# A change to a kernel

A Trainium2 kernel in Tile. Each change is traced through the code before it is run; then its result is given, and at the end why.

## The reference

~~~python
import numpy as np
import jax
import jax.numpy as jnp
def _softmax(x, axis=-1):
    return jax.nn.softmax(x, axis=axis)
def _gelu(x):
    return jax.nn.gelu(x, approximate=True)
def _silu(x):
    return jax.nn.silu(x)
def _sigmoid(x):
    return jax.nn.sigmoid(x)
def _layernorm(x, axis=-1, eps=1e-5):
    m = jnp.mean(x, axis=axis, keepdims=True)
    v = jnp.var(x, axis=axis, keepdims=True)
    return (x - m) / jnp.sqrt(v + eps)
def _scatter_add(tgt, idx, src, axis=0):
    return tgt.at[idx].add(src)
def _segment_sum(src, seg, n):
    return jax.ops.segment_sum(src, seg, n)
kernel_name = 'mk_conv_seq_d1_conv_nchw512_10f044'
def setup_inputs(seed: int = 0):
    np.random.seed(seed)
    _w = jnp.asarray
    def _rec_inputs():
        import jax
        import jax.numpy as jnp
        _gk = jax.random.key(seed)
        x = 7.22e-05 + 1 * jax.random.normal(jax.random.fold_in(_gk, 1), (16, 512, 32, 32), jnp.float32)
        return x
    x = _rec_inputs()
    def _L0_conv_setup():
        import jax, jax.numpy as jnp
        import numpy as np
        NUM_HEADS = 4
        NUM_GROUPS = 8
        EPS = 1e-05
        key = jax.random.key(seed)
        ks = jax.random.split(key, 4)
        b, c, h, w = (16, 512, 32, 32)
        x = jax.random.normal(ks[0], (b, c, h, w), dtype=jnp.float32)
        norm_gamma = jnp.ones((c,), dtype=jnp.float32)
        norm_beta = jnp.zeros((c,), dtype=jnp.float32)
        qkv_w = jax.random.normal(ks[1], (3 * c, c), dtype=jnp.float32) * c ** (-0.5)
        qkv_b = jnp.zeros((3 * c,), dtype=jnp.float32)
        proj_w = jax.random.normal(ks[2], (c, c), dtype=jnp.float32) * c ** (-0.5)
        proj_b = jnp.zeros((c,), dtype=jnp.float32)
        return {'x': x, 'norm_gamma': norm_gamma, 'norm_beta': norm_beta, 'qkv_w': qkv_w, 'qkv_b': qkv_b, 'proj_w': proj_w, 'proj_b': proj_b}
    _L0_conv_all = _L0_conv_setup()
    _L0_conv_in = {k: v for k, v in _L0_conv_all.items() if k in ('norm_gamma', 'norm_beta', 'qkv_w', 'qkv_b', 'proj_w', 'proj_b', )}
    del _L0_conv_all
    return {
        "x": x,
        "L0_conv_norm_gamma": _L0_conv_in["norm_gamma"],
        "L0_conv_norm_beta": _L0_conv_in["norm_beta"],
        "L0_conv_qkv_w": _L0_conv_in["qkv_w"],
        "L0_conv_qkv_b": _L0_conv_in["qkv_b"],
        "L0_conv_proj_w": _L0_conv_in["proj_w"],
        "L0_conv_proj_b": _L0_conv_in["proj_b"],
    }
def reference(x, L0_conv_norm_gamma, L0_conv_norm_beta, L0_conv_qkv_w, L0_conv_qkv_b, L0_conv_proj_w, L0_conv_proj_b):
    import jax
    import jax.numpy as jnp
    def _L0_conv_ref(x, norm_gamma, norm_beta, qkv_w, qkv_b, proj_w, proj_b):
        import jax, jax.numpy as jnp
        import numpy as np
        NUM_HEADS = 4
        NUM_GROUPS = 8
        EPS = 1e-05
        b, c, h, w = x.shape
        nh = NUM_HEADS
        dh = c // nh
        n = h * w
        xg = x.reshape(b, NUM_GROUPS, -1)
        mu = jnp.mean(xg, axis=-1, keepdims=True)
        var = jnp.var(xg, axis=-1, keepdims=True)
        xn = ((xg - mu) * jax.lax.rsqrt(var + EPS)).reshape(b, c, h, w)
        xn = xn * norm_gamma[:, None, None] + norm_beta[:, None, None]
        qkv = jnp.einsum('oc,bchw->bohw', qkv_w, xn) + qkv_b[:, None, None]
        q, k, v = jnp.split(qkv, 3, axis=1)
        def to_heads(t):
            return t.reshape(b, nh, dh, n).transpose(0, 1, 3, 2)
        q, k, v = (to_heads(q), to_heads(k), to_heads(v))
        scale = dh ** (-0.5)
        attn = jax.nn.softmax(jnp.einsum('bhnd,bhmd->bhnm', q, k) * scale, axis=-1)
        out = jnp.einsum('bhnm,bhmd->bhnd', attn, v)
        out = out.transpose(0, 1, 3, 2).reshape(b, c, h, w)
        out = jnp.einsum('oc,bchw->bohw', proj_w, out) + proj_b[:, None, None]
        return x + out
    def _gn(v, G=32, eps=1e-5):
        B_, C_, H_, W_ = v.shape
        g = v.reshape(B_, G, C_ // G, H_, W_)
        m = jnp.mean(g, axis=(2, 3, 4), keepdims=True)
        s = jnp.var(g, axis=(2, 3, 4), keepdims=True)
        return ((g - m) / jnp.sqrt(s + eps)).reshape(v.shape)
    def _ln_c(v, eps=1e-6):
        m = jnp.mean(v, axis=1, keepdims=True)
        s = jnp.var(v, axis=1, keepdims=True)
        return (v - m) / jnp.sqrt(s + eps)
    def _ln_t(v, eps=1e-5):
        m = jnp.mean(v, axis=-1, keepdims=True)
        s = jnp.var(v, axis=-1, keepdims=True)
        return (v - m) / jnp.sqrt(s + eps)
    def _to_tokens(v):
        B_, C_, H_, W_ = v.shape
        return v.reshape(B_, C_, H_ * W_).transpose(0, 2, 1)
    def _from_tokens(t, like):
        B_, C_, H_, W_ = like.shape
        return t.transpose(0, 2, 1).reshape(B_, C_, H_, W_)
    x = _L0_conv_ref(x, L0_conv_norm_gamma, L0_conv_norm_beta, L0_conv_qkv_w, L0_conv_qkv_b, L0_conv_proj_w, L0_conv_proj_b)
    return x
~~~

## The kernel

This version passes the check below. Parts that the changes do not touch are left out, as marked.

~~~python
import math
from contextlib import ExitStack, nullcontext
import concourse.bass as bass
import concourse.tile as tile
from concourse import mybir
from concourse.bass import ds, ts
from concourse.masks import make_identity
from concourse._compat import with_exitstack
F32 = mybir.dt.float32
I32 = mybir.dt.int32
AF = mybir.ActivationFunctionType
ALU = mybir.AluOpType
AX = mybir.AxisListType
P = 128
HEADS = 4
# ... lines 16 to 21 left out
class Norm:
# ... lines 23 to 27 left out
    def chunk(self, mv, x, c):
        for step in self.chunk_steps(mv, x, c):
            step()
# ... lines 31 to 38 left out
    def group(self, mv, first=0):
        for step in self.group_steps(mv, first):
            step()
        return self.result
    def group_steps(self, mv, first=0, sign=1.0):
# ... lines 44 to 69 left out
    def shift(self, mu, sc, first=0):
# ... lines 71 to 84 left out
def attention_block(
    ctx: ExitStack,
    tc: tile.TileContext,
    x: bass.AP,
    gamma: bass.AP,
    beta: bass.AP,
    qkv_wT: bass.AP,
    qk_b: bass.AP,
    v_b: bass.AP,
    proj_wT: bass.AP,
    proj_b: bass.AP,
    out: bass.AP,
):
    nc = tc.nc
    B, C, N = x.shape
    NCC = C // P
    NH2 = N // HALF
    NB = N // P
    GC = C // GROUPS
    SCALE = 1.0 / math.sqrt(C // HEADS)
    assert C // HEADS == P and P % GC == 0 and GC % 32 == 0 and NCC == 4 and NH2 == 2
    dims = (B, C, N, NCC, NH2, NB, GC, SCALE)
    const = ctx.enter_context(tc.tile_pool(name="const", bufs=1))
    avg = const.tile([P, P], F32, name="avg")
    neghalf = const.tile([P, NCC], F32, name="neghalf")
    gamma_sb = const.tile([P, NCC], F32, name="gamma_sb")
    beta_sb = const.tile([P, NCC], F32, name="beta_sb")
    qkb_sb = const.tile([P, 2 * NCC], F32, name="qkb_sb")
    vb_sb = const.tile([P, NCC], F32, name="vb_sb")
    projb_sb = const.tile([P, NCC], F32, name="projb_sb")
    flag = const.tile([1, 1], I32, name="flag")
    consts = (avg, neghalf, gamma_sb, beta_sb, qkb_sb, vb_sb, projb_sb)
    sources = (gamma, beta, qkv_wT, qk_b, v_b, proj_wT, proj_b)
    with ExitStack() as fast:
        fast_path(fast, tc, x, sources, out, consts, flag, dims)
    redo = nc.values_load(flag[0:1, 0:1], min_val=0, max_val=1,
                          skip_runtime_bounds_check_because="a comparison's result: 0 or 1")
    with tc.If(redo > 0, label="redo"):
        with ExitStack() as general:
            general_path(general, tc, x, sources, out, consts, dims)
FACTORS = {
    1: ("a11", "b11"), 2: ("a12", "b21"), 3: ("s4", "b22"), 4: ("a22", "t4"),
    5: ("s1", "t1"), 6: ("s2", "t2"), 7: ("s3", "t3"),
}
SLOTS = {
    "a11": (0, 0), "a12": (0, 1), "s1": (0, 2), "s2": (0, 3),
    "a21": (1, 0), "s3": (1, 0), "a22": (1, 1), "s4": (1, 2),
}
PARTS = (4, 3)
KC = 2
Q = 256
OUTER = ((1, 5), (2, 6), (7, 4), (3,))
ORDER = (1, 2, 6, 5, 7, 4, 3)
THIRDS = ((7, 8), (5, 2), (3, 4), (0, 1), (11, 6), (13, 10), (9,), (14, 12))
W3 = 342
S3 = (0, 341, 682)
H3 = W3 // 2
RAW_B = {7: (0, 2), 8: (1, 0), 10: (1, 1), 13: (0, 1)}
RAW_A = {3: (1, 0), 4: (2, 1), 5: (2, 0), 9: (0, 1)}
FORMS_B = {
    1: ((5, "+", (0, 0), (0, 2)), (2, "+", (0, 2), (1, 0))),
    2: ((3, "-", (0, 0), (1, 0)), (4, "+", (1, 0), (1, 2))),
    3: ((0, "-", (1, 1), (1, 2)), (1, "-", 3, (0, 1))),
    4: ((11, "+", (0, 2), 0), (6, "-", (0, 2), (1, 2))),
    6: ((9, "+", 1, (1, 1)),),
    7: ((14, "-", (0, 0), (0, 1)), (12, "-", (0, 1), 11)),
}
FORMS_A = (
    (8, "+", (1, 0), (1, 1)), (2, "-", 8, (2, 1)), (7, "-", 2, (2, 0)),
    (13, "+", (0, 0), (1, 0)), (11, "-", 13, 7), (10, "+", (0, 1), (1, 1)),
    (0, "+", 10, 11), (6, "-", (2, 1), (1, 1)), (12, "+", (0, 0), (2, 0)),
    (14, "+", (0, 0), (0, 1)), (1, "-", (1, 0), (0, 1)),
)
PLACES = (
    (0, (0, 2)), (1, (0, 1)), (2, (0, 1)), (1, (0, 2)), (0, (1, 2)), (2, (0, 2)),
    (1, (1,)), (1, (0, 2)),
)
BIASED = {0: "-q-v", 2: "v", 3: "v", 5: "k+v", 12: "k-v", 14: "q+v"}
BIASED_PROJ = {2: 0, 3: 0, 7: 1}
# ... lines 164 to 170 stand in the diff
FIRST_UNITS = (
    1, 0, 1, 1, 1, 2, 1, 2, 2, 1, 1, 2, 3, 2, 3, 3, 2, 2, 3, 4, 3, 4, 4, 3, 3, 4, 4, 4, 4,
)
def fast_path(ctx, tc, x, sources, out, consts, flag, dims):
    nc = tc.nc
    B, C, N, NCC, NH2, NB, GC, SCALE = dims
    gamma, beta, qkv_wT, qk_b, v_b, proj_wT, proj_b = sources
    avg, neghalf, gamma_sb, beta_sb, qkb_sb, vb_sb, projb_sb = consts
    HC = C // 2
    PAIRS = HEADS // 2
    DRAM, PSUM = bass.MemoryType.DRAM, bass.MemoryType.PSUM
    one = ctx.enter_context(tc.tile_pool(name="one", bufs=1))
    wpool = ctx.enter_context(tc.tile_pool(name="w", bufs=2))
    xpool = ctx.enter_context(tc.tile_pool(name="x", bufs=1))
    tpool = ctx.enter_context(tc.tile_pool(name="t", bufs=1))
    rpool = ctx.enter_context(tc.tile_pool(name="r", bufs=1))
    qkpool = ctx.enter_context(tc.tile_pool(name="qk", bufs=PAIRS))
    vpool = ctx.enter_context(tc.tile_pool(name="v", bufs=3))
    opool = ctx.enter_context(tc.tile_pool(name="o", bufs=HEADS + 2))
    ppool = ctx.enter_context(tc.tile_pool(name="p", bufs=3))
    lpool = ctx.enter_context(tc.tile_pool(name="l", bufs=1))
    upool = ctx.enter_context(tc.tile_pool(name="u", bufs=2))
    ypool = ctx.enter_context(tc.tile_pool(name="y", bufs=2))
    gn = ctx.enter_context(tc.tile_pool(name="gn", bufs=2))
    dpool = ctx.enter_context(tc.tile_pool(name="rows", bufs=4, space=DRAM))
    kept = ctx.enter_context(tc.tile_pool(name="kept", bufs=1, space=DRAM))
    ps_s = ctx.enter_context(tc.tile_pool(name="ps_s", bufs=2, space=PSUM))
    ps_o = ctx.enter_context(tc.tile_pool(name="ps_o", bufs=1, space=PSUM))
    ps_a = ctx.enter_context(tc.tile_pool(name="ps_a", bufs=2, space=PSUM))
    opening_banks = ExitStack()
    banks = {"first": opening_banks.enter_context(
        tc.tile_pool(name="ps_y", bufs=2, space=PSUM)
    )}
    def other_banks():
        opening_banks.close()
        banks["own"] = ctx.enter_context(tc.tile_pool(name="ps_z", bufs=1, space=PSUM))
    spans = one.tile([BLK, B * HEADS], F32, name="spans")
    ones = one.tile([BLK, 1], F32, name="ones")
    table = one.tile([P, 2, BLK], F32, name="table")
    xs, xb, vs, qs, ks, os_, ob = {}, {}, {}, {}, {}, {}, {}
    mvs, scaled, xw, qw = {}, {}, {}, {}
    old = min(OLD, B)
    every_x = xpool.tile([P, NCC * N], F32, tag="x", name="x")
    def load_x(b, chunks=range(NCC)):
        for c in chunks:
            if b not in xw:
                xw[b] = every_x
            xs[b, c] = xw[b][:, ts(c, N)]
            for half in range(NH2 if b == 0 else 1):
                i = ts(half, HALF) if b == 0 else ds(0, N)
                eng = nc.gpsimd if b > 0 else nc.scalar if half == 1 else nc.sync
                dma = eng.dma_start(xs[b, c][:, i], x[b, ts(c, P), i])
                if b > 0:
                    tc.keep_in_program_order(dma)
    home = {
        h: tpool.tile([P, 4, HALF], F32, tag=f"home{h}", name=f"home_{h}") for h in "AB"
    }
    load_x(0)
    primer = one.tile([BLK, 1], F32, name="primer")
    nc.gpsimd.memset(ones, 1.0)
    nc.scalar.activation(primer, ones, AF.Exp)
    nc.vector.memset(avg, 0.0)
    for g in range(P // GC):
        nc.vector.memset(avg[ts(g, GC), ts(g, GC)], 1.0 / GC)
    nc.vector.memset(neghalf, -0.5)
    nc.gpsimd.memset(table, 0.0)
    for t, src in ((gamma_sb, gamma), (beta_sb, beta)):
        nc.gpsimd.dma_start(t, src)
    norm = Norm(nc, gn, ps_o, avg, neghalf, gamma_sb, beta_sb, NCC, N, ("o0", "o1"))
    def stats_steps(b, c):
        mean, spread_ = table[:, 0, c : c + 1], table[:, 1, c : c + 1]
        t = {}
        def first():
            if b == 1 and c < KC:
                if c == 0:
                    beside["junk"] = opool.tile([P, N], F32, tag="o", name="junk_1")
                t["junk"] = beside["junk"]
            else:
                t["junk"] = lpool.tile(
                    [P, N], F32, tag="rinv" if b > old and c < NCC - 1 else "tt",
# ... lines 251 to 264 left out
    def stats_group(b):
# ... lines 266 to 289 left out
        def part(n, step):
            with tc.issue_after(added[b - 1, 1, n].ins), tc.high_priority(2 * URGENT):
                step()
        first, second = (2, 3) if b == 1 else (3, 4) if b <= old else (2, 2)
# ... lines 294 to 352 left out
    for site in (*range(PAIRS), "proj", "v"):
        for g, group in enumerate(OUTER):
            for t, m in enumerate(PARTS):
                store[site, g, t] = kept.tile(
                    [P, len(group), m, P], F32, name=f"kept_{site}_{g}_{t}"
                )
    def stage_blocks(site):
        raw = raw_blocks(site)
# ... lines 361 to 366 left out
        for n in names[:4]:
            load_block(st[n].rearrange("p (s d) -> p s d", d=P), raw[n])
# ... lines 369 to 372 left out
    def group_weights(site, g, first):
        group = OUTER[g]
        n = len(group)
# ... lines 376 to 387 left out
        st, raw = stage[site], raw_blocks(site)
        for i, p in enumerate(group):
            name = FACTORS[p][0]
            for t in range(2):
                rows = w[t][:, i, 0:2, :]
                flat = rows.rearrange("p s d -> p (s d)")
                if name in raw:
                    nc.sync.dma_start(
                        rows, raw[name][:, ts(t, P)].rearrange("(k p) d -> p k d", p=P)
# ... lines 397 to 429 left out
        first = 0
# ... lines 431 to 551 left out
    def two_levels(name, site, b, blocks, finish, sums="make", homes="BBBB", prepare=None):
# ... lines 553 to 604 left out
        def group_units(g):
            group = OUTER[g]
            n = len(group)
# ... lines 608 to 630 left out
            def out_(which, a, c=None):
# ... lines 632 to 639 left out
                else:
                    if g == 0:
                        turns = b < old and (b > 0 or site not in range(PAIRS))
                        turns = turns and (site != "proj" or b + 1 < old)
# ... lines 644 to 662 left out
            def empty(dst, src, row):
# ... lines 664 to 667 left out
                if not prepare or not any(f in BIASED_PROJ for f in group):
                    nc.scalar.copy(dst, src)
                    return
                for i, f in enumerate(group):
# ... lines 672 to 683 left out
            def unit(*steps):
                def one():
                    for f in steps:
# ... lines 687 to 692 left out
            def end():
                combine(g)
                if g == len(OUTER) - 1:
                    with placed():
                        run(pending)
                    pending.clear()
# ... lines 699 to 737 left out
        def combine(g):
# ... lines 739 to 762 left out
            elif g == 3 and opening:
# ... lines 764 to 776 left out
                beside["second head"] = second_head
# ... lines 778 to 807 left out
            head_tiles(b, pair)
            i = of * HEADS + h
            return nc.vector.scalar_tensor_tensor(
                st[b, h][:, ts(half, HALF)], a, qkb_sb[:, i : i + 1], c, ALU.add, ALU.add
            )
        return two_levels(
            f"qk_{b}_{pair}", pair, b, lambda: xb[b], finish,
            "make" if pair or b == 0 else "keep",
            "ABBB" if pair else "ABAB" if b > 0 else "BCBC",
        )
    def v_units(b, jj):
        def mm(acc, i, first):
            wi, bn = wv[FACTORS[i][0]], FACTORS[i][1]
            for k in range(KC):
                for g in range(2):
                    ins = nc.tensor.matmul(
                        acc[:, ts(g, HC)], xb[b][bn][k][:, ts(2 * jj + g, P)], wi[:, k, :],
                        start=(first and g == 0 and k == 0), stop=(k == KC - 1),
                        skip_group_check=True,
                    )
                    if first and i != 2:
                        tc.keep_in_program_order(ins)
                    run(between.pop((jj, i, 2 * k + g), ()))
        def out_(which, a, c=None):
            pair, half = int(which[1]) - 1, int(which[2]) - 1
            if (b, pair) not in vs:
                vs[b, pair] = vpool.tile([P, 2, NB, P], F32, tag="v", name=f"v_{b}_{pair}")
            j = half * (NB // 2) + 2 * jj
            dst = vs[b, pair][:, :, j : j + 2, :].rearrange("p h j d -> p j h d")
            def view(t):
                return t.rearrange("p (j h d) -> p j h d", j=2, h=2)
            if c is None:
                nc.scalar.copy(dst, view(a))
            else:
                nc.vector.tensor_add(dst, view(a), view(c))
        return strassen(f"v_{b}_{jj}", mm, out_, upper_first=True)
    def v_groups(b):
        rows = {}
        def finish(which, h, a, c):
            pair, half = int(which[1]) - 1, int(which[2]) - 1
            if h == 0:
                rows["to"] = ypool.tile(
                    [P, KC, HALF], F32, tag="y", name=f"vt_{b}_{pair}_{half}"
                )
            t = c if which == "c22" else a
            i = 2 * pair + h
            nc.vector.scalar_tensor_tensor(t, a, vb_sb[:, i : i + 1], c, ALU.add, ALU.add)
            turn_v(b, pair, half, h, t, rows["to"][:, h], rows)
        return two_levels(f"v_{b}", "v", b, lambda: xb[b], finish, "load", "ABAB")
    def turn_v(b, pair, half, h, t, u, rows):
        n = P // BLK
        to = u.rearrange("p (q i j) -> p j q i", q=n, i=BLK)
        of = t.rearrange("p (j q i) -> p j q i", q=n, i=BLK)
        for k in range(HALF // P):
            nc.vector.transpose(to[:, k], of[:, k])
        if h == 0:
            rows[half] = dpool.tile(
                [2 * P, HALF], F32, tag="v", name=f"vd_{b}_{pair}_{half}"
            )
        nc.gpsimd.dma_start(rows[half][ts(h, P), :], u)
        if h == 1:
            read_v(b, pair, half, rows[half])
    def read_v(b, pair, half, rows):
        n = P // BLK
        if (b, pair) not in vs:
            vs[b, pair] = vpool.tile(
                [P, NH2, 2, P, NB // NH2], F32, tag="v", name=f"v_{b}_{pair}"
            )
        for q in range(n):
            nc.gpsimd.dma_start(
                vs[b, pair][ts(q, BLK), half].rearrange(
                    "m h (k i) j -> m (h k) (i j)", k=n
                ),
                rows.rearrange("(k m) (q e) -> q m k e", m=BLK, q=n)[q],
            )
    def wide_x(b, r, n):
        return xw[b][:, ts(r, KC * N)].rearrange("p (k n) -> p k n", k=KC)[
            :, :, ds(S3[n], W3)
# ... lines 886 to 891 stand in the diff
        late["reads"] = []
        count = len(THIRDS)
        def parts(G):
            return divmod(G, count)
        def size(G):
            return len(THIRDS[G % count])
        def block(G, i, r, ch):
            f = THIRDS[G % count][i]
            if f in RAW_B:
                return xw[b][:, ds(raw_at(f, r, ch), H3)]
            return forms[G][:, r, i, ts(ch, H3)]
        def raw_at(f, r, ch):
            row, n = RAW_B[f]
            return (KC * row + r) * N + S3[n] + ch * H3
        def all_blocks(G, r, ch):
            group = THIRDS[G % count]
            if group[0] in RAW_B:
                first_, last_ = (raw_at(f, r, ch) for f in group)
                d = last_ - first_
                begin = min(first_, NCC * N - 2 * d)
                assert begin >= 0 and first_ - begin + H3 <= d
                return xw[b][:, ds(begin, 2 * d)].rearrange(
                    "p (i q) -> p i q", q=d
                )[:, :, ds(first_ - begin, H3)]
            return forms[G][:, r, : size(G), ts(ch, H3)]
        def make_forms(G):
            p, g = parts(G)
            if g not in FORMS_B:
                return
            n = size(G)
            forms[G] = tpool.tile([P, KC, 2, W3], F32, tag="f", bufs=3, name=f"f_{b}_{G}")
            def of(what):
                return wide_x(b, *what) if isinstance(what, tuple) else made[what]
            for i, (f, op, a, c) in enumerate(FORMS_B[g]):
                made[f] = forms[G][:, :, i, :]
                eng = nc.vector
                (eng.tensor_add if op == "+" else eng.tensor_sub)(made[f], of(a), of(c))
        def sum_tile(G, m):
            k = int(m[1]) - 1
            n = size(G)
            if (G, "all") not in sums:
                t = home_c if HOMES[G] == "C" else home[HOMES[G]].rearrange("p m q -> p (m q)")
                sums[G, "all"] = t[:, : 4 * n * H3].rearrange("p (m i q) -> p m i q", m=4, q=H3)
            sums[G, m] = sums[G, "all"][:, k]
            return sums[G, m]
        def make_sum(G, m):
            p, g = parts(G)
            if p:
                return
            n = size(G)
            to = sum_tile(G, m)
            a, c = {
                "t1": ("b12", "b11"), "t2": ("b22", "t1"), "t3": ("t2", "b11"),
                "t4": ("b21", "t2"),
            }[m]
            def of(what):
                if what[0] == "t":
                    return sums[G, what]
                return all_blocks(G, int(what[1]) - 1, int(what[2]) - 1)
            with ExitStack() as order:
                if G == 0 and m in ("t1", "t2"):
                    order.enter_context(tc.issue_after(added[b - 1, 1, NB - 1].ins))
                    order.enter_context(tc.high_priority(URGENT))
                nc.vector.tensor_sub(to, of(a), of(c))
            if m in ("t2", "t4"):
                i = 2 * (m == "t4")
                t = dpool.tile(
                    [P, 2, n, H3], F32, tag=f"{m}_{g}_", bufs=1, name=f"kept3_{m}_{g}"
                )
                inner_kept[b, g, m] = t
                nc.gpsimd.dma_start(t, sums[G, "all"][:, i : i + 2])
        def load_sum(G, m):
            g = G % count
            for k in range(4):
                sum_tile(G, f"t{k + 1}")
            i = 2 * (m == "t4")
            nc.sync.dma_start(sums[G, "all"][:, i : i + 2], inner_kept[b, g, m])
        def load_weights(G, t):
# ... lines 970 to 993 stand in the diff
            n = size(G)
            group = THIRDS[g]
            dst, src = (
                t if t.ndim == 3 else t.rearrange("p (i q) -> p i q", q=H3) for t in (dst, src)
            )
            if not any(f in BIASED for f in group):
                nc.scalar.copy(dst, src)
                return
            for i, f in enumerate(group):
                if f not in BIASED:
                    nc.scalar.copy(dst[:, i, :], src[:, i, :])
                    continue
                nc.scalar.activation(
                    dst[:, i, :], src[:, i, :], AF.Identity, bias=column(BIASED[f], p, row)
                )
        def column(what, p, row):
            k = KC * p + row
            return biases[what][:, k : k + 1]
        where_is = {}
        def reserve(G):
            g = G % count
            i, slots = PLACES[g]
            for f, s in zip(THIRDS[g], slots):
                assert (i, s) not in where_is.values(), (G, f, where_is)
                where_is[f] = i, s
        def at(f, row=None):
            i, s = where_is[f]
            return R[i][:, s] if row is None else R[i][:, s, row, :]
        def group_units(G):
            p, g = parts(G)
            n = size(G)
            group = THIRDS[g]
            def mm(acc, j, start):
                an, bn = FACTORS[j]
                t, slot = SLOTS[an]
                for i in range(n):
                    moving = sums[G, bn][:, i, :] if bn[0] == "t" else block(
                        G, i, int(bn[1]) - 1, int(bn[2]) - 1
                    )
                    latest["product"] = nc.tensor.matmul(
                        acc[:, ts(i, H3)], wts[G, t][:, i, slot, :], moving,
                        start=(start and i == 0), stop=True, skip_group_check=True,
                    )
            def out_(which, a, c=None):
                row, half = int(which[1]) - 1, int(which[2]) - 1
                i, slots = PLACES[g]
                if which == "c11":
                    while pending and pending[0][0] <= G - 2:
                        pending.pop(0)[1]()
                    reserve(G)
                if i not in R:
                    R[i] = rpool.tile([P, 3, 2, W3], F32, tag=f"r{i}", name=f"r3_{b}_{i}")
                step = slots[-1] - slots[0] if n > 1 else 1
                dst = R[i][:, slots[0] : slots[-1] + 1 : step, row, ts(half, H3)]
                def view(t):
                    return t[:, : n * H3].rearrange("p (i q) -> p i q", q=H3)
                with tc.high_priority(URGENT):
                    if c is None:
                        evict(dst, view(a), row, G)
                    else:
                        out = nc.vector.tensor_add(dst, view(a), view(c))
                        if which == "c22":
                            late["third"] = out
            us = strassen(
                f"t_{b}_{G}", mm, out_, n * H3,
                copy=lambda dst, src, row: evict(dst, src, row, G), seeded=True,
            )
            def before(k):
                def after_(H, kk, f, *args):
                    if H < 2 * count and k == kk:
                        f(H, *args)
                if G == 0 and k == 0:
                    load_weights(0, 0)
                    load_weights(0, 1)
                    make_sum(0, "t1")
                    make_sum(0, "t2")
                if G == 0 and k == 1:
# ... lines 1071 to 1077 stand in the diff
                after_(G, 5, keep_weights, 1)
                after_(G + 1, 1, make_forms)
                after_(G + 1, 2, make_sum, "t1")
                after_(G + 1, 3, make_sum, "t2")
                after_(G + 1, 4, make_sum, "t3")
                after_(G + 1, 5, make_sum, "t4")
                H = FOLLOWS.get(G)
                if H is not None:
                    for hh in H:
                        for kk, m in ((4, "t2"), (6, "t4")):
                            after_(hh, kk, load_sum, m)
            def unit(k):
                def one():
                    before(k)
                    us[k]()
                    if k == len(us) - 1:
                        combine(G)
                    if pending:
                        pending.pop(0)[1]()
                    if waiting and late["heads"]:
                        run(waiting)
                        waiting.clear()
                    if G == 2 * count - 1 and k == len(us) - 1:
                        late["tail"] = [f for _, f in pending]
                        pending.clear()
                return one
            return [unit(k) for k in range(len(us))]
        def turn_part(p, h, part):
            half, q = divmod(part, 2)
            if (p, half) not in turned:
                turned[p, half] = [
                    ypool.tile([P, KC, HALF], F32, tag="y", name=f"vu_{b}_{p}_{half}"), 0
                ]
            u = turned[p, half][0]
            n = P // BLK
            to = u[:, h].rearrange("p (q i j) -> p j q i", q=n, i=BLK)[:, ds(2 * q, 2)]
            of = made["vt"][:, h, ts(part, Q)].rearrange("p (j q i) -> p j q i", q=n, i=BLK)
            for k in range(2):
                nc.vector.transpose(to[:, k], of[:, k])
            turned[p, half][1] += 1
            if turned[p, half][1] < 2 * KC:
                return
            rows = dpool.tile([2 * P, HALF], F32, tag="v", name=f"vd_{b}_{p}_{half}")
            nc.gpsimd.dma_start(rows.rearrange("(h p) e -> p h e", h=KC), u)
            def back():
                read_v(b, p, half, rows)
            if p == 0:
                back()
            else:
                late["reads"].append(back)
        turned = {}
        def combine(G):
            p, g = parts(G)
            def free(*fs):
                for f in fs:
                    del where_is[f]
            def op(add, o, i, j, frees=()):
                def one():
                    a, c = at(i), at(j)
                    (nc.vector.tensor_add if add else nc.vector.tensor_sub)(at(o), a, c)
                    free(*frees)
                pending.append((G, one))
            def final(m, n, add, i, j, frees=()):
                def qk():
                    head_tiles(b, p)
                    dst = qw[b, p][m // 2][:, :, ds(S3[n], W3)]
                    (nc.vector.tensor_add if add else nc.vector.tensor_sub)(dst, at(i), at(j))
                    free(*frees)
                def q_or_k():
                    if p == 0 or late["heads"]:
                        qk()
                    else:
                        waiting.append(qk)
                def v():
                    if "vt" not in made:
                        made["vt"] = vpool.tile([P, KC, N], F32, tag="v", name=f"vt_{b}")
                    (nc.vector.tensor_add if add else nc.vector.tensor_sub)(
                        made["vt"][:, :, ds(S3[n], W3)], at(i), at(j)
# ... lines 1156 to 1235 left out
    def take(where):
# ... lines 1237 to 1244 left out
        builder.clear()
# ... lines 1246 to 1260 left out
            def of(what):
                return quads(2 * what[0] + what[1]) if isinstance(what, tuple) else made[what]
            for f, op, a, e in FORMS_A[first:last]:
                eng = nc.vector
                made[f] = slot(f)
                (eng.tensor_add if op == "+" else eng.tensor_sub)(made[f], of(a), of(e))
        def send(first, last):
            for i in (first, first + 4):
                e = min(last, i + 4 if i == first else last)
                t = builder["tiles"][2 if i % 6 == 0 else 1]
                t = t[:, : e - i] if i % 6 == 0 else t[:, ds(2, e - i)]
                nc.sync.dma_start(forms_kept[p, c][:, i:e], t)
        def send_raw():
            for f, n in ((9, 2), (4, 1), (5, 1)):
                m, k = RAW_A[f]
                t = builder["tiles"][(2 * m + k) // 4]
                nc.sync.dma_start(
                    forms_kept[p, c][:, ds(kept_a.index(f), n)],
                    t[:, ds((2 * m + k) % 4, n)],
                )
        def first_sends():
            send(0, 6)
            send_raw()
        return (
            load, lambda: behind(added[max(added)], lambda: add(0, 3)),
            lambda: behind(added[max(added)], lambda: add(3, 6)),
            first_sends,
            lambda: behind(added[max(added)], lambda: add(6, 9)),
            lambda: behind(added[max(added)], lambda: add(9, 11)), lambda: send(6, 11),
        )
    def load_quads(p, g, c, w, eng):
        at = [kept_a.index(f) for f in THIRDS[g]]
        if len(at) == 2 and at[1] == at[0] + 1:
            eng.dma_start(w[:, :, 0:2, :], forms_kept[p, c][:, ds(at[0], 2)])
            return
        for i, k in enumerate(at):
            eng.dma_start(w[:, i, 0:2, :], forms_kept[p, c][:, k])
    def inner_weights(w, n, which=("s1", "s3")):
        def of(m):
            t, s = SLOTS[m]
            return w[t][:, :n, s, :]
        if "s1" in which:
            nc.vector.tensor_add(of("s1"), of("a21"), of("a22"))
        if "s3" in which:
            nc.vector.tensor_sub(of("s3"), of("a11"), of("a21"))
        if "s1" in which:
            nc.vector.tensor_sub(of("s2"), of("s1"), of("a11"))
        if "s3" in which:
            nc.vector.tensor_sub(of("s4"), of("a12"), of("s2"))
    def inner_steps(p, g, turn):
        n = len(THIRDS[g])
        w = {}
        def load():
            for t, m in enumerate(PARTS):
                flat = builder["tiles"][2 if t else turn].rearrange("p s k d -> p (s k d)")
                w[t] = flat[:, : 2 * m * P].rearrange("p (i s d) -> p i s d", i=2, s=m)
            for c in range(2):
                load_quads(p, g, c, w[c], nc.sync)
        def make():
            inner_weights(w, n)
        def send():
            for t in range(2):
                nc.sync.dma_start(store3[p, g, t], w[t][:, :n])
        return load, make, send
    extras = {}
    def lay_builder():
        def at(head, half, step):
            s, h = divmod(half + 16 * head, 2)
            extras.setdefault((s, h), []).append(step)
        if old == B:
            return
        at(HEADS, 4, lambda: behind(added[max(added)], sum_biases))
        chunks = [(p, c) for p in range(PAIRS) for c in range(2)]
        groups = [divmod(G, len(THIRDS)) for G in EARLY]
        turn = 0
        for head, tasks in BUILD:
            for what, half in tasks:
                if what == "clear":
# ... lines 1339 to 1345 stand in the diff
                    turn = 1 - turn
                    at(head, half, load)
                    at(head, half + 3, lambda make=make: behind(added[max(added)], make))
                    at(head, half + 3, send)
                else:
                    at(head, half, lambda what=what: take(what))
        assert not chunks
        assert not groups
    def v_block(b, h, j):
        v, n = vs[b, h // 2], NB // NH2
        return v[:, h % 2, j, :] if b == 0 else v[:, j // n, h % 2, :, j % n]
    def proj_groups(b):
        ys = {}
        def place(which):
            row, half = int(which[1]) - 1, int(which[2]) - 1
            return lambda t: t[b, ts(row, KC * P), ts(half, HALF)].rearrange(
                "(r p) n -> p r n", p=P
            )
        def prepare(which):
            own = which == "c12"
            t = ys[which] = own_t4(f"y_{b}_{which}") if own else ypool.tile(
                [P, KC, HALF], F32, tag="y", name=f"y_{b}_{which}"
            )
            eng = nc.sync if own else nc.gpsimd
            dma = eng.dma_start(t, place(which)(x))
            tc.add_manual_dep(
                dma.ins, last_eviction[b].ins.name,
                mybir.DependencyInfo(
                    mybir.DependencyClass.Sync, mybir.DependencyReason.DATA
                ),
                reason="residual",
            )
        def finish(which, a, c):
            t = ys[which]
            if c is None:
                nc.vector.tensor_add(t, a, t)
                return
            nc.vector.tensor_add(t, t, c)
            latest["sent"] = nc.gpsimd.dma_start(place(which)(out), t)
        return two_levels(
            f"pp_{b}", "proj", b, lambda: ob[b], finish,
            homes="BFBF" if b + 1 >= old else "BBBB", prepare=prepare,
        )
    ps, tot, po, rinv, last_eviction = {}, {}, {}, {}, {}
    inverse, rows_of, added, exps = {}, {}, {}, {}
    steps = B * HEADS * NB
    def where(s):
        bh, j = divmod(s, NB)
        return (*divmod(bh, HEADS), j)
    def scores(s, half):
        if (s, half) == (1, 0):
            return
        score(s, half)
        if s + half == 0:
            score(1, 0)
    def score(s, half):
        b, h, j = where(s)
        sc = ps_s.tile([P, HALF], F32, tag="s", name=f"s_{s}_{half}")
        with tc.issue_after(latest["product"].ins) if s + half == 0 else nullcontext():
            latest["score"] = nc.tensor.matmul(
                sc, ks[b, h][:, ts(j, P)], qs[b, h][:, ts(half, HALF)], start=True, stop=True
            )
        if half == 0:
            ps[s] = ppool.tile([P, N], F32, tag="p", name=f"p_{s}")
        with tc.high_priority(URGENT):
            exps[s] = nc.scalar.activation(ps[s][:, ts(half, HALF)], sc, AF.Exp, scale=SCALE)
        if not (h == 1 and j == 6 and 0 < b < B - 1):
            running_sum(s, half)
    def running_sum(s, half):
        b, h, j = where(s)
        by_half = b == B - 1
        i = ts(half, HALF) if by_half else ds(0, N)
        if j == 0 or (half == 0 and not by_half):
            return
        if j == 1:
            if (b, h) not in tot:
                tot[b, h] = lpool.tile([P, N], F32, tag="tot", name=f"tot_{b}_{h}")
            nc.vector.tensor_add(tot[b, h][:, i], ps[s - 1][:, i], ps[s][:, i])
# ... lines 1424 to 1462 left out
    def spread_inverse(b, h, step):
        if step == 0:
# ... lines 1465 to 1522 left out
    def staggered(lists, starts=None):
        starts = starts or (0, 4, 8, 16)[: len(lists)]
        at = [(a + i, g, u) for g, (a, us) in enumerate(zip(starts, lists))
# ... lines 1526 to 1587 left out
        def mm(acc, r, p, first, ks=range(KC), columns=slice(None)):
# ... lines 1589 to 1679 left out
    def plan_head(b, h):
        plan = [[] for _ in range(NB)]
        halfway.clear()
# ... lines 1683 to 1688 left out
        if h == 0:
            if b > 0:
                if b < old:
# ... lines 1692 to 1695 left out
                if old <= b < B - 1:
                    plan[5].append(lambda: load_x(b + 1, range(NCC)))
            else:
                products(plan, staggered(next_qk.pop(), (0, 4, 8, 12)), 0)
                plan[1].append(beside["second head"])
                plan[3].append(lambda: load_x(1, range(KC)))
                for c in range(KC):
                    for half, step in enumerate(stats_steps(1, c)):
                        plan[4 + 2 * c].append(lambda step=step: behind_exp(step))
        elif h == 1:
# ... lines 1706 to 1712 left out
            else:
                chunks = range(NCC) if b > 0 else range(KC, NCC)
                if b < old:
# ... lines 1716 to 1719 left out
                if b >= old:
                    for c in chunks:
                        for i, step in enumerate(stats_steps(b + 1, c)):
                            at = (0, 1, 2, 2, 3, 4, 4, 5)[2 * c + i]
                            add_at(plan, at, lambda step=step: behind_exp(step))
# ... lines 1725 to 1734 left out
                elif b >= old:
# ... lines 1736 to 1740 left out
                for r in range(2):
# ... lines 1742 to 1745 left out
                    if b >= old:
# ... lines 1747 to 1754 left out
                if b + 1 < old:
# ... lines 1756 to 1778 left out
        elif b + 1 >= old:
# ... lines 1780 to 1808 left out
    def open_image(units):
# ... lines 1810 to 1875 left out
        def stats_on_vector(c):
            st = gn.tile([P, NH2, 6], F32, tag="st", name=f"st_{c}")
            steps = [
# ... lines 1879 to 1881 left out
            steps.append(lambda: pin(
                dve.bn_aggr(mvs[0][:, c, :], st.rearrange("p h s -> p (h s)"))
            ))
            return steps, st[:, 0, 1:2]
# ... lines 1886 to 1902 left out
        steps, pivot = stats_on_vector(0)
        run(steps[:1])
        upper.pivot(0, pivot)
        run(steps[1:])
        warm(3, "warm_1")
        upper.about_on_scalar(0)
        steps, pivot = stats_on_vector(1)
        run(steps[:1])
        upper.pivot(1, pivot)
        warm(4, "warm_2")
        run(steps[1:])
# ... lines 1914 to 1933 left out
        steps, pivot = stats_on_vector(NCC - 1)
        run(steps)
        xb[0] = halves([xs[0, c] for c in range(NCC)], "x")
        bl = xb[0]
        def urgent(step, *args):
            with tc.high_priority(URGENT):
                step(*args)
# ... lines 1941 to 1988 left out
    for s in range(steps + 1):
        units = []
        if s < steps:
# ... lines 1992 to 1998 left out
            if j == NB - 1 and h == 2 and b + 1 < old:
# ... lines 2000 to 2002 left out
        if NB < s < steps and s % NB == 1:
            denominators(*where(s - 2)[:2])
        for half in range(NH2):
            if s < steps:
# ... lines 2007 to 2010 left out
                if half == 1 and j == (5 if (b, h) == (old, 0) else 4) and s > NB:
# ... lines 2012 to 2021 left out
            if halfway and s < steps:
# ... lines 2023 to 2032 left out
        if s < steps and h == 1 and j == 6 and 0 < b < B - 1:
# ... lines 2034 to 2039 left out
def general_path(ctx, tc, x, sources, out, consts, dims):
# ... lines 2041 to 2063 left out
    with tc.For_i(0, B, 1) as b:
# ... lines 2065 to 2073 left out
        mu, sc = norm.group(mv)
# ... lines 2075 to 2138 left out
def kernel(**inputs):
# ... lines 2140 to 2166 left out
    args.append(nc.dram_tensor("out_y", (b, c, h * w), F32, kind="ExternalOutput").ap())
# ... lines 2168 to 2171 left out
~~~

## The check

Each version is built for the chip and then run in the instruction-level simulator with its race detector on. The run must end, and the outputs must be finite and agree with the reference within bounds. A version can fail by a data race, a semaphore race, a deadlock, NaN or inf, wrong values, a read of memory that it has not written, or a refusal by the build. The simulator fills memory that was never written with NaN and refuses most reads of bytes that still belong to an earlier tile. Tile gives a tile its slot at its first write; tiles of one tag take their slots in the order in which the code first writes them, while other ready work may be reordered; a deadlock over slots is found when the kernel is built.

## Change 1, to the kernel above

~~~diff
--- before.py
+++ after.py
@@ -164,7 +164,8 @@
 HOMES = "ABABABCABABABACB"
 OLD = 2
 EARLY = (0, 1, 2, 3, 4)
-BUILD = ((2, (("o", 0), ("forms", 0), ("forms", 8))),(3, (("forms", 0), ("group", 8), ("clear", 12))),(4, (("v", 1), ("forms", 1), ("group", 8), ("group", 12))),(5, (("group", 0), ("group", 4), ("clear", 8))))
+BUILD = ((2, (("o", 0), ("forms", 0), ("forms", 8))),(3, (("forms", 0), ("group", 7), ("group", 11), ("clear", 15))),(4, (("v", 1), ("forms", 1), ("group", 10), ("group", 14))),(5, (("group", 2), ("clear", 6))))
+SECOND = (8, 9)
 FOLLOWS = {
     5: (8,), 7: (9,), 8: (10,), 9: (11,), 10: (12,), 11: (13,), 12: (14, 15),
 }
@@ -886,6 +887,8 @@
         ]
     def thirds(b):
         first = b == old
+        def raw(G):
+            return (first and G not in EARLY) or (b == old + 1 and G in SECOND)
         R, forms, made, sums, wts = {}, {}, {}, {}, {}
         pending, waiting = [], []
         late["heads"] = False
@@ -970,24 +973,24 @@
             p, g = parts(G)
             m, n = PARTS[t], size(G)
             wts[G, t] = wpool.tile([P, 2, m, P], F32, tag=f"w{t}", name=f"w{t}_{b}_{G}")
-            if first and G not in EARLY:
+            if raw(G):
                 load_quads(p, g, t, wts[G, t], nc.sync)
             else:
                 nc.sync.dma_start(wts[G, t][:, :n], store3[p, g, t])
         def sum_weights(G):
             p, g = parts(G)
-            if first and G not in EARLY:
+            if raw(G):
                 w = [wts[G, t] for t in range(2)]
                 with tc.issue_after(late["third"].ins), tc.high_priority(URGENT):
                     inner_weights(w, size(G), ("s1",))
         def more_weights(G):
-            if first and G not in EARLY:
+            if raw(G):
                 w = [wts[G, t] for t in range(2)]
                 with tc.high_priority(URGENT):
                     behind(added[max(added)], lambda: inner_weights(w, size(G), ("s3",)))
         def keep_weights(G, t):
             p, g = parts(G)
-            if first and G not in EARLY:
+            if raw(G) and not (first and G in SECOND):
                 nc.sync.dma_start(store3[p, g, t], wts[G, t][:, : size(G)])
         def evict(dst, src, row, G):
             p, g = parts(G)
@@ -1071,7 +1074,7 @@
                     make_sum(0, "t3")
                     make_sum(0, "t4")
                 after_(G + 1, 0, load_weights, 0)
-                after_(G + 1, 1 if first and G + 1 not in EARLY else 3, load_weights, 1)
+                after_(G + 1, 1 if raw(G + 1) else 3, load_weights, 1)
                 after_(G, 1, sum_weights)
                 after_(G, 2, more_weights)
                 after_(G, 3, keep_weights, 0)
@@ -1339,7 +1342,7 @@
                     at(head, half, builder.clear)
                 elif what == "forms":
                     steps = form_steps(*chunks.pop(0))
-                    for i, step in zip((0, 2, 3, 4, 5, 6, 7), steps):
+                    for i, step in zip((0, 2, 3, 4, 5, 6, 7) if head < 4 else (0, 4, 5, 6, 7, 8, 9), steps):
                         at(head, half + i, step)
                 elif what == "group":
                     load, make, send = inner_steps(*groups.pop(0), turn)
~~~

### Trace

1. Hunks in order.
- Hunk 1: `BUILD` is retimed (group and clear half-steps in heads 3, 4 and 5). `SECOND = (8, 9)` is new. Touches the builder's borrowed "o" and "v" tiles, `forms_kept` and `store3`.
- Hunk 2: new helper `raw(G)` in `thirds`.
- Hunk 3: `load_weights`, `sum_weights`, `more_weights` and `keep_weights` use `raw`. Touches tags `w0`, `w1` and DRAM `store3`.
- Hunk 4: the half-step of the second weight load of G+1 follows `raw(G + 1)`.
- Hunk 5: the seven form steps take offsets (0,4,5,6,7,8,9) from head 4 on.

2. Do the tasks consume the lists exactly? Forms: two in head 2, one in head 3, one in head 4, which is 4, and `chunks` has 2 × 2 = 4. Groups: two in head 3, two in head 4, one in head 5, which is 5, and `EARLY` has 5. So `assert not chunks` and `assert not groups` hold. Both offset tuples have seven entries for the seven returned steps, so `zip` drops none.

3. Head 3 by hand. Forms (1,0) runs at 0, 2, 3, 4, 5, 6, 7. Group 0 has `load` at 7, and make and send at 10. Both the last form send and the group load fall on absolute half 16*3+7 = 55, so key (27, 1). Is the load placed before the send that still reads `tiles[2]`? `extras.setdefault((s, h), []).append(step)` appends in task order, and forms comes first. `send(6, 11)` reads `tiles[2]` and `tiles[1]`, then the load overwrites `tiles[0]` and `tiles[2]`. That write after read is in program order, and Tile generates the wait.

4. Group 1 has turn 1: load at 11 into `tiles[1]` and `tiles[2]`, make and send at 14, clear at 15. The send of group 0, at 10, reads `tiles[2]` before the load at 11. `load` fills `w` from `builder["tiles"]` while the dictionary is filled; make and send use `w`. The clear at 15 follows the last use at 14.

5. Do group loads read forms already stored? Groups 0 to 4 have p = 0. `forms_kept[0, 0]` is written in head 2 by half 7. `forms_kept[0, 1]` starts at half 8 and its last send is at 8+7 = 15. The first group load is at head 3, half 7. A store and the later load that reads its bytes back on one queue are not ordered by the queue (the Trainium skill's DMA page says the completion semaphore is needed), but the store and the load touch the same DRAM tile, and the dependency is recorded with its wait.

6. Head 4. `take("v")` is at half 1, and forms (1,1) loads at 1, appended after the take. Adds are at 5 and 6, `first_sends` at 7, adds at 8 and 9, `send(6, 11)` at 10. The adds of 8 overwrite slots that `first_sends` read at 7, in the right order. Group 2 (turn 0) loads at 10, again behind the send at that key; the last read of the raw quads in `tiles[0]` is the add at 9. Its make and send are at 13.

7. Group 3 (turn 1) loads at 14, with make and send at half 17: 17 + 64 = 81, key (40, 1). Group 4 in head 5 loads at half 2: 2 + 80 = 82, key (41, 0). 81 is before 82, so the send of group 3 reads `tiles[2]` before the load of group 4 overwrites it. Make and send of group 4 are at 5, clear at 6. No step falls after a clear.

8. Can holding the "o" tiles longer, to half 14 instead of 11 of head 3, block a slot? `opool` has `HEADS + 2` = 6 slots. The body of `take` and the first write of each output tile are left out. The output of head 3 needs the products of its last score step, s = 31, and the extra hold ends at half 14 of that head, s = 31, half 0. A wait for that slot therefore points back to work issued earlier, if the output is written after its last product. Nothing printed writes another "o" tile between halves 12 and 15; `junk_1` belongs to head 0. The "v" hold ends two halves earlier than before (last send at 5 instead of 7), which only relaxes `vpool`.

9. Delayed make steps: `behind(added[max(added)], make)` looks up the key at run time, so it names an add already issued. The edge points backwards and gives no cycle. `sum_biases` stays at head 4, half 4; its body is left out. It formerly shared that half with an add step and now precedes the adds. Nothing printed has it read form tiles, though this cannot be confirmed.

10. Image b = 2 = `old`. `raw(G)` is true for G = 5..15, as before. `keep_weights` now skips G = 8, 9. Those fill `store3[1, 0, t]` and `store3[1, 1, t]`, since `divmod(8, 8)` = (1, 0) and `divmod(9, 8)` = (1, 1). Who reads these before they are written? Image 2 loads its own from `forms_kept`. Image 3 has `b == old + 1 and G in SECOND`, so `load_weights` takes the `load_quads` branch and does not read `store3`. `keep_weights` there evaluates `raw(G) and not (first and ...)` = True, since `first` is False, and stores both parts at k = 3 and 5. Image 4 has `raw(8)` False and reads them one image later. Every reader has a writer.

11. Are the stored bytes complete in image 3? At k = 1, `sum_weights` makes s1 = a21 + a22 and s2 = s1 − a11. At k = 2, `more_weights` makes s3 in slot (1, 0), over a21, then s4 = a12 − s2 in (1, 2). s1 read a21 before s3 replaced it. Part 0 (a11, a12, s1, s2) is stored at k = 3 and part 1 (s3, a22, s4) at k = 5. The printed `ORDER` 1, 2, 6, 5, 7, 4, 3 uses s2 in its third place and s3 in its fifth. The uses follow the writes exactly as for G = 8 in image 2.

12. Are names live in image 3? `late["third"]` is set at every c22 add, without regard to `first`, so G = 7 and G = 8 supply it before G = 8 and G = 9 use it. It is a VectorE add, the same engine as the sums. `forms_kept[1, c]` was written in heads 3 and 4. Its allocation is left out, but image 2 already reads all its parts up to G = 15, and nothing printed rewrites it afterwards.

13. Weight slots: `w0` and `w1` have two slots each. In image 3 during G = 7, the part 1 load for G = 8 moves from k = 3 to k = 1. It needs the slot of G = 6, whose matmuls are issued. At G = 9, the load of G = 10 is not raw and stays at k = 3. Write order per tag stays 7, 8, 9, 10. `raw(16)` at G = 15 in the first image is True, but `H < 2 * count` discards the call.

14. New operands: `inner_weights` adds fp32 SBUF views starting at partition 0, legal on VectorE, with both inputs in one quadrant. No shape grows and no pool is added.

15. Forecast: the riskiest new accesses are the image 4 reads of `store3[1, 0]` and `store3[1, 1]`, closed by `raw(G) and not (first and G in SECOND)` being true in image 3. The remaining risk is a slot cycle over "o" in unprinted lines. The printed order points all waits backwards, so a pass is expected.

Verdict before the run: it passes the check (chance of passing: 88 in 100).

### Result

The version passed the check. It also gave the right result on a Trainium2 chip.

## Why change 1 passed

A near version produced NaN or inf:

~~~text
NonfiniteError: dt.float32@s_82_1_4120_set:[[512, 128], [1, 512]]_acted has 6 nonfinite elements, 0.0091552734375%
~~~

From that version to this one:

~~~diff
--- before.py
+++ after.py
@@ -164,6 +164,7 @@
 HOMES = "ABABABCABABABACB"
 OLD = 2
-EARLY = (0, 1, 2, 3, 4, 10)
-BUILD = ((2, (("o", 0), ("forms", 0), ("forms", 8))),(3, (("forms", 0), ("group", 6), ("group", 9), ("group", 12), ("clear", 15))),(4, (("v", 1), ("forms", 1), ("group", 10), ("group", 14))),(5, (("group", 2), ("clear", 6))))
+EARLY = (0, 1, 2, 3, 4)
+BUILD = ((2, (("o", 0), ("forms", 0), ("forms", 8))),(3, (("forms", 0), ("group", 7), ("group", 11), ("clear", 15))),(4, (("v", 1), ("forms", 1), ("group", 10), ("group", 14))),(5, (("group", 2), ("clear", 6))))
+SECOND = (8, 9)
 FOLLOWS = {
     5: (8,), 7: (9,), 8: (10,), 9: (11,), 10: (12,), 11: (13,), 12: (14, 15),
@@ -887,4 +888,6 @@
     def thirds(b):
         first = b == old
+        def raw(G):
+            return (first and G not in EARLY) or (b == old + 1 and G in SECOND)
         R, forms, made, sums, wts = {}, {}, {}, {}, {}
         pending, waiting = [], []
@@ -971,5 +974,5 @@
             m, n = PARTS[t], size(G)
             wts[G, t] = wpool.tile([P, 2, m, P], F32, tag=f"w{t}", name=f"w{t}_{b}_{G}")
-            if first and G not in EARLY:
+            if raw(G):
                 load_quads(p, g, t, wts[G, t], nc.sync)
             else:
@@ -977,10 +980,10 @@
         def sum_weights(G):
             p, g = parts(G)
-            if first and G not in EARLY:
+            if raw(G):
                 w = [wts[G, t] for t in range(2)]
                 with tc.issue_after(late["third"].ins), tc.high_priority(URGENT):
                     inner_weights(w, size(G), ("s1",))
         def more_weights(G):
-            if first and G not in EARLY:
+            if raw(G):
                 w = [wts[G, t] for t in range(2)]
                 with tc.high_priority(URGENT):
@@ -988,5 +991,5 @@
         def keep_weights(G, t):
             p, g = parts(G)
-            if first and G not in EARLY:
+            if raw(G) and not (first and G in SECOND):
                 nc.sync.dma_start(store3[p, g, t], wts[G, t][:, : size(G)])
         def evict(dst, src, row, G):
@@ -1072,5 +1075,5 @@
                     make_sum(0, "t4")
                 after_(G + 1, 0, load_weights, 0)
-                after_(G + 1, 1 if first and G + 1 not in EARLY else 3, load_weights, 1)
+                after_(G + 1, 1 if raw(G + 1) else 3, load_weights, 1)
                 after_(G, 1, sum_weights)
                 after_(G, 2, more_weights)
~~~

The tightest spot is the hand-over of the builder's shared tiles in head 3. `forms` starts at half 0, and its seventh step, `send(6, 11)`, runs at half 7. It reads `tiles[2][:, :4]` and then `tiles[1]`. The first `group` has turn 0, and its `load` writes `tiles[0]` and `tiles[2]`. With `("group", 7)` both steps get the key (27, 1), and `extras.setdefault((s, h), []).append(step)` keeps task order, so the send comes first.

The near version had `("group", 6)`. Its load took the key (27, 0), after `add(9, 11)` but before the send. Tile orders the accesses as the code writes them, so there was no race. `send(6, 11)` stored group 0's weights as some of the forms in `forms_kept[1, 0]`.

That tile feeds pair 1 of image 2. The message names `s_82_1`, and `where(82)` gives b = 2, h = 2, j = 2, a head of pair 1. Six nonfinite elements of 65536 (0.00916%) look like wrong but finite scores that likely overflowed in `AF.Exp`, rather than unwritten memory.

The deciding rule follows from the code: the `at` key of a load that overwrites a borrowed tile must not precede the key of that tile's last send. The new `SECOND` path also holds, because image 3 stores what image 4 reads.

The trace in hindsight. Step 3 decided the case: it put the last form send and the first group load on the same key, 16*3 + 7 = 55, and closed the question by append order. That is the order the near version broke. Step 10 closes the new reads of `store3` for G = 8 and 9. Step 8 rested on the left-out body of `take` and on the unprinted first write of the output tile, and step 9 on the left-out `sum_biases`. The pass settles both doubts for this build: no slot cycle over "o" was found, and moving the adds behind `sum_biases` did no harm.

To carry over. When a schedule table moves a load into tiles that an earlier task still has to send, compute the key of that task's last send and of the load, and on a tie check the append order. Tile will faithfully order a premature overwrite without reporting a race.
